# A change to a kernel

A Trainium2 kernel in Tile for eight cores. Each change is traced through the code before it is run; then its result is given, and at the end why.

## The reference

~~~python
import numpy as np
import jax
import jax.numpy as jnp
def _softmax(x, axis=-1):
    return jax.nn.softmax(x, axis=axis)
def _gelu(x):
    return jax.nn.gelu(x, approximate=True)
def _silu(x):
    return jax.nn.silu(x)
def _sigmoid(x):
    return jax.nn.sigmoid(x)
def _layernorm(x, axis=-1, eps=1e-05):
    m = jnp.mean(x, axis=axis, keepdims=True)
    v = jnp.var(x, axis=axis, keepdims=True)
    return (x - m) / jnp.sqrt(v + eps)
def _scatter_add(tgt, idx, src, axis=0):
    return tgt.at[idx].add(src)
def _segment_sum(src, seg, n):
    return jax.ops.segment_sum(src, seg, n)
kernel_name = 'mk_adaln_ffn_d1_seqx_r2_6b2e8a'
def setup_float32(seed: int=0):
    np.random.seed(seed)
    _w = jnp.asarray
    def _rec_inputs():
        import jax
        import jax.numpy as jnp
        _rk = jax.random.key(0)
        x = -0.000125 + 0.9999 * jax.random.normal(jax.random.fold_in(_rk, 1), (32, 128, 2048), jnp.float32)
        _lenS = 128 - jax.random.randint(jax.random.fold_in(_rk, 7), (32,), 0, max(1, 128 // 4) + 1, jnp.int32)
        _lenS2 = 128 - jax.random.randint(jax.random.fold_in(_rk, 8), (32,), 0, max(1, 128 // 4) + 1, jnp.int32)
        cond_128 = 0.0061147 + 1.02565 * jax.random.normal(jax.random.fold_in(_rk, 11), (32, 128), jnp.float32)
        return (x, cond_128)
    x, cond_128 = _rec_inputs()
    def _L0_cond_setup():
        import jax, jax.numpy as jnp
        import numpy as np
        K = 8
        T = 1.0
        D_EMBD = 128
        IN_C = 128
        OUT_C = 128
        BS = 32
        H = 2048
        HID = 128
        key = jax.random.key(0)
        ks = jax.random.split(key, 10)
        s = lambda fan_in: 1.0 / np.sqrt(fan_in)
        return {'x': jax.random.normal(ks[0], (BS, IN_C, H), dtype=jnp.float32), 'embedding': jax.random.normal(ks[1], (BS, D_EMBD), dtype=jnp.float32), 'W0': jax.random.normal(ks[2], (D_EMBD, HID), dtype=jnp.float32) * s(D_EMBD), 'b0': jnp.zeros((HID,), dtype=jnp.float32), 'W1': jax.random.normal(ks[3], (HID, HID), dtype=jnp.float32) * s(HID), 'b1': jnp.zeros((HID,), dtype=jnp.float32), 'W2': jax.random.normal(ks[4], (HID, K), dtype=jnp.float32) * s(HID), 'b2': jnp.zeros((K,), dtype=jnp.float32), 'weight': jax.random.normal(ks[5], (K, OUT_C, IN_C, 1), dtype=jnp.float32) * s(IN_C), 'bias_k': jax.random.normal(ks[6], (K, OUT_C), dtype=jnp.float32) * 0.1}
    _L0_cond_all = _L0_cond_setup()
    _L0_cond_in = {k: v for k, v in _L0_cond_all.items() if k in ('W0', 'b0', 'W1', 'b1', 'W2', 'b2', 'weight', 'bias_k')}
    del _L0_cond_all
    def _L0_ffn_setup():
        import jax, jax.numpy as jnp
        import numpy as np
        @jax.custom_vjp
        def ste_sign(w):
            return jnp.sign(w)
        def _ste_fwd(w):
            return (jnp.sign(w), w)
        def _ste_bwd(w, g):
            mask = ((w > -1) & (w < 1)).astype(g.dtype)
            return (g * mask,)
        ste_sign.defvjp(_ste_fwd, _ste_bwd)
        key = jax.random.key(0)
        k = jax.random.split(key, 6)
        B, S, H, O, E = (4, 1024, 2048, 2048, 8)
        return {'x': jax.random.normal(k[0], (B, S, H), dtype=jnp.float32), 'weight': jax.random.normal(k[1], (O, H), dtype=jnp.float32) * 0.02, 'bias': jax.random.normal(k[2], (O,), dtype=jnp.float32) * 0.02, 'gate_w': jax.random.normal(k[3], (E, H), dtype=jnp.float32) * 0.02, 'in_channel_scale': jax.random.normal(k[4], (E, H), dtype=jnp.float32), 'out_channel_scale': jax.random.normal(k[5], (E, O), dtype=jnp.float32)}
    _L0_ffn_all = _L0_ffn_setup()
    _L0_ffn_in = {k: v for k, v in _L0_ffn_all.items() if k in ('weight', 'bias', 'gate_w', 'in_channel_scale', 'out_channel_scale')}
    del _L0_ffn_all
    return {'x': x, 'cond_128': cond_128, 'L0_cond_W0': _L0_cond_in['W0'], 'L0_cond_b0': _L0_cond_in['b0'], 'L0_cond_W1': _L0_cond_in['W1'], 'L0_cond_b1': _L0_cond_in['b1'], 'L0_cond_W2': _L0_cond_in['W2'], 'L0_cond_b2': _L0_cond_in['b2'], 'L0_cond_weight': _L0_cond_in['weight'], 'L0_cond_bias_k': _L0_cond_in['bias_k'], 'L0_ffn_weight': _L0_ffn_in['weight'], 'L0_ffn_bias': _L0_ffn_in['bias'], 'L0_ffn_gate_w': _L0_ffn_in['gate_w'], 'L0_ffn_in_channel_scale': _L0_ffn_in['in_channel_scale'], 'L0_ffn_out_channel_scale': _L0_ffn_in['out_channel_scale']}
def reference_float32(x, cond_128, L0_cond_W0, L0_cond_b0, L0_cond_W1, L0_cond_b1, L0_cond_W2, L0_cond_b2, L0_cond_weight, L0_cond_bias_k, L0_ffn_weight, L0_ffn_bias, L0_ffn_gate_w, L0_ffn_in_channel_scale, L0_ffn_out_channel_scale):
    import jax
    import jax.numpy as jnp
    def _L0_cond_ref(x, embedding, W0, b0, W1, b1, W2, b2, weight, bias_k):
        import jax, jax.numpy as jnp
        import numpy as np
        K = 8
        T = 1.0
        D_EMBD = 128
        IN_C = 128
        OUT_C = 128
        BS = 32
        H = 2048
        HID = 128
        h = jax.nn.gelu(embedding @ W0 + b0, approximate=False)
        h = jax.nn.gelu(h @ W1 + b1, approximate=False)
        att = jax.nn.softmax((h @ W2 + b2) / T, axis=-1)
        agg_w = jnp.einsum('bk,koi->boi', att, weight[..., 0])
        agg_b = att @ bias_k
        out = jnp.einsum('boi,bih->boh', agg_w, x) + agg_b[:, :, None]
        return out
    def _L0_ffn_ref(x, weight, bias, gate_w, in_channel_scale, out_channel_scale):
        import jax, jax.numpy as jnp
        import numpy as np
        @jax.custom_vjp
        def ste_sign(w):
            return jnp.sign(w)
        def _ste_fwd(w):
            return (jnp.sign(w), w)
        def _ste_bwd(w, g):
            mask = ((w > -1) & (w < 1)).astype(g.dtype)
            return (g * mask,)
        ste_sign.defvjp(_ste_fwd, _ste_bwd)
        B, S, H = x.shape
        xf = x.reshape(-1, H)
        router_logits = xf @ gate_w.T
        routing = jax.nn.softmax(router_logits.astype(jnp.float32), axis=1).astype(x.dtype)
        in_scale = routing @ in_channel_scale
        out_scale = routing @ out_channel_scale
        wb = ste_sign(weight)
        out = xf * in_scale @ wb.T * out_scale + bias
        return out.reshape(B, S, -1)
    x = x + _L0_ffn_ref(_L0_cond_ref(x, cond_128, L0_cond_W0, L0_cond_b0, L0_cond_W1, L0_cond_b1, L0_cond_W2, L0_cond_b2, L0_cond_weight, L0_cond_bias_k), L0_ffn_weight, L0_ffn_bias, L0_ffn_gate_w, L0_ffn_in_channel_scale, L0_ffn_out_channel_scale)
    return x
_drawn_inputs = setup_float32
def setup_float32(seed=0):
    import zlib
    import numpy as np
    out = dict(_drawn_inputs(seed))
    spreads = {'L0_cond_b0': (0.0, 0.1), 'L0_cond_b1': (0.0, 0.1), 'L0_cond_b2': (0.0, 0.1)}
    factors = {'L0_ffn_bias': 6.988}
    for name, (base, spread) in spreads.items():
        noise = np.random.default_rng([zlib.crc32(name.encode()), seed]).standard_normal(out[name].shape)
        drawn = base * np.exp(spread * noise) if base else spread * noise
        out[name] = jnp.asarray(drawn.astype(out[name].dtype))
    for name, factor in factors.items():
        out[name] = (out[name] * factor).astype(out[name].dtype)
    return out
def setup_inputs():
    return {k: jnp.asarray(v).astype(jnp.bfloat16) for k, v in setup_float32(0).items()}
def reference(**inputs):
    out = reference_float32(**{k: v.astype(jnp.float32) for k, v in inputs.items()})
    return jax.tree.map(lambda v: v.astype(jnp.bfloat16), out)
~~~

## The kernel

This version passes the check below.

~~~python
import concourse.bass as bass
import concourse.tile as tile
from concourse import mybir
from concourse.masks import make_identity
from concourse.libnrt import PhysicalAddress
from concourse.kernels.custom_comms.operand import get_peer_info
from concourse.replica_groups import logical_to_physical_core_id
from contextlib import ExitStack
BF = mybir.dt.bfloat16
F32 = mybir.dt.float32
I8 = mybir.dt.int8
ACTF = mybir.ActivationFunctionType
ALU = mybir.AluOpType
AX = mybir.AxisListType
CORES = ("core_a", "core_b", "hbm")
def input_shard_spec():
    return {
        "x": (CORES, None, None),
        "cond_128": (CORES, None),
    }
def kernel(tc, ins, outs):
    nc = tc.nc
    out = outs[0].rearrange("b o h -> (b o) h")
    P = 128
    NB = 4
    H = 2048
    HC = H // P
    NJ = 4
    JW = 512
    SL = JW // 8
    E = 8
    NR = NJ * NB + 4
    NW = 8
    ND = 7
    G = 16
    HH = HC // 2
    x = ins["x"]
    W = ins["L0_ffn_weight"].rearrange("(j r q) h -> j r q h", j=NJ, r=8)
    ET = mybir.EngineType
    PE, POOL, ACT, DVE = ET.PE, ET.Pool, ET.Activation, ET.DVE
    with ExitStack() as ctx:
        const = ctx.enter_context(tc.tile_pool(name="const", bufs=1))
        work = ctx.enter_context(tc.tile_pool(name="work", bufs=2))
        ps_z = ctx.enter_context(tc.tile_pool(name="ps_z", bufs=2, space=bass.MemoryType.PSUM))
        ps_s = ctx.enter_context(tc.tile_pool(name="ps_s", bufs=2, space=bass.MemoryType.PSUM))
        ps_m = ctx.enter_context(tc.tile_pool(name="ps_m", bufs=4, space=bass.MemoryType.PSUM))
        recv = const.tile([P, NR - ND - NW - 1, 7, JW], BF, name="recv")
        rx = nc.dram_tensor("rx_rounds", [7, ND, P, JW], BF)
        wt = const.tile([P, NJ, 2, 8, HH * SL], BF, name="wt")
        wi = const.tile([P, NJ, 2, 8, HH * SL], I8, name="wi")
        wts = const.tile([P, NJ, HC, SL], I8, name="wts")
        T1 = wi[:, 0].rearrange("p h r f -> p (h r f)").bitcast(BF).rearrange("p (r f) -> p r f", r=8)
        T2 = wi[:, 1].rearrange("p h r f -> p (h r f)").bitcast(BF).rearrange("p (r f) -> p r f", r=8)
        T4 = wi[:, 2].rearrange("p h r f -> p (h r f)").bitcast(BF).rearrange("p (r f) -> p r f", r=8)
        cc = ctx.enter_context(tc.collective(replica_groups=[list(range(8))], sems=2 * NJ + NR + 1,
                                             shared_outs=[recv[:], rx[:], wt[:], wi[:]]))
        sched = ExitStack()
        sched.enter_context(tc.manual_schedule(engines={PE, POOL, ACT, DVE}))
        def ctile(shape, dt, name):
            return const.tile(shape, dt, name=name)
        def column(v):
            return v.rearrange("(d o) -> d o", o=1)
        embT = ctile([P, NB], BF, "embT")
        W0 = ctile([P, P], BF, "W0")
        W1 = ctile([P, P], BF, "W1")
        W2 = ctile([P, E], BF, "W2")
        b01 = ctile([P, 2], BF, "b01")
        b0f = ctile([P, 1], F32, "b0f")
        b1f = ctile([P, 1], F32, "b1f")
        zero = ctile([P, 1], F32, "zero")
        warm = ctile([P, 2], F32, "warm")
        b2Pf = ctile([P, 1], F32, "b2Pf")
        b2 = ctile([P, E], BF, "b2")
        wkP = ctile([P, E, P], BF, "wkP")
        bkP = ctile([P, P], BF, "bkP")
        wn = ctile([P, H], BF, "wn")
        xs = [ctile([P, H], BF, f"x{b}") for b in range(NB)]
        fb = ctile([P, H], BF, "fb")
        sc = ctile([P, H], BF, "sc")
        oc = ctile([P, JW], BF, "oc")
        ident = ctile([P, P], BF, "ident")
        ones = ctile([P, P], BF, "ones")
        scr = xs[3]
        nc.vector.memset(scr[:, 0:JW], 0.0)
        nc.vector.memset(zero[:], 0.0)
        nc.vector.memset(ones[:], 1.0 / G)
        nc.vector.memset(bkP[:], 0.0)
        nc.vector.memset(sc[:], 0.0)
        us = [ctile([P, HC, P], BF, f"yT{b}") for b in range(NB)]
        wnb = [wn[:], us[NB - 1][:].rearrange("p c t -> p (c t)")]
        def load_w(j, eng, pid):
            k = j % 2
            eng.dma_start(out=wnb[j // 2][k * SL:(k + 1) * SL, :],
                          in_=W[j, bass.ds(pid, 1), :, :].rearrange("r q h -> (r q) h"))
        def load_fb(c0, c1):
            nc.gpsimd.dma_start(out=fb[:, c0:c1], in_=ins["L0_ffn_bias"][c0:c1].rearrange("(o k) -> o k", o=1)
                                .broadcast_to([P, c1 - c0]))
        half = H // 2
        nc.sync.dma_start(out=embT[:], in_=ins["cond_128"].rearrange("b d -> d b"),
                          allow_slow_non_contiguous=True)
        nc.scalar.dma_start(out=W0[:], in_=ins["L0_cond_W0"][:, :])
        nc.sync.dma_start(out=b01[:, 0:1], in_=column(ins["L0_cond_b0"]), allow_slow_non_contiguous=True)
        nc.scalar.dma_start(out=W1[:], in_=ins["L0_cond_W1"][:, :])
        nc.scalar.activation(warm[:, 0:1], zero[:], ACTF.Gelu)
        nc.sync.dma_start(out=b01[:, 1:2], in_=column(ins["L0_cond_b1"]), allow_slow_non_contiguous=True)
        nc.scalar.dma_start(out=xs[0][:, 0:half], in_=x[0, :, 0:half])
        pid_s = nc.sync.partition_id()
        load_w(0, nc.sync, pid_s)
        nc.scalar.dma_start(out=wkP[:], in_=ins["L0_cond_weight"].rearrange("k (g e) i u -> (k g) e (i u)", e=E))
        nc.sync.dma_start(out=xs[0][:, half:H], in_=x[0, :, half:H])
        nc.sync.dma_start(out=xs[1][:], in_=x[1])
        nc.gpsimd.dma_start(out=W2[:], in_=ins["L0_cond_W2"][:, :])
        nc.gpsimd.dma_start(out=b2[:], in_=ins["L0_cond_b2"].rearrange("(o k) -> o k", o=1).broadcast_to([P, E]))
        make_identity(nc, ident[:])
        nc.gpsimd.dma_start(out=bkP[:].rearrange("(k g) o -> k g o", g=G)[:, 0, :], in_=ins["L0_cond_bias_k"][:, :])
        nc.gpsimd.dma_start(out=sc[96:96 + E, :], in_=ins["L0_ffn_gate_w"][:, :])
        nc.gpsimd.dma_start(out=sc[0:E, :], in_=ins["L0_ffn_in_channel_scale"][:, :])
        nc.gpsimd.dma_start(out=sc[32:32 + E, :], in_=ins["L0_ffn_in_channel_scale"][:, :])
        for j in range(NJ):
            nc.gpsimd.dma_start(out=oc[32 * j:32 * j + E, :], in_=ins["L0_ffn_out_channel_scale"][:, j * JW:(j + 1) * JW])
        rpad, rT = [], []
        for i in range(2):
            rpad.append(ctile([P, 4, 32], BF, f"rpad{i}"))
            nc.gpsimd.memset(rpad[i][:], 0.0)
        for b in range(NB):
            rT.append(ctile([P, P], BF, f"rT{b}"))
        ob = [ctile([P, 2 * JW], BF, f"ob{t}") for t in range(NB)]
        S1, S2 = (wn[:, k * HH * P:(k + 1) * HH * P].rearrange("p (c t) -> p c t", t=P) for k in range(2))
        S4 = ctile([P, HH, P], BF, "S4")[:]
        pid_p = nc.gpsimd.partition_id()
        nc.vector.tensor_copy(b0f[:], b01[:, 0:1])
        nc.vector.tensor_copy(b1f[:], b01[:, 1:2])
        mask = ctile([P, G], BF, "mask")
        maskf = ctile([P, G], F32, "maskf")
        nc.vector.reduce_sum(maskf[:], ident[:].rearrange("p (k g) -> p g k", g=G), axis=AX.X)
        nc.vector.tensor_copy(mask[:], maskf[:])
        b2k = ctile([P, E], F32, "b2k")
        nc.vector.reduce_sum(b2k[:], ident[:].rearrange("p (k g) -> p k g", g=G), axis=AX.X)
        nc.vector.tensor_tensor(b2k[:], b2k[:], b2[:], ALU.mult)
        nc.vector.reduce_sum(b2Pf[:], b2k[:], axis=AX.X)
        W2r = ctile([P, E, G], BF, "W2r")
        nc.vector.tensor_copy(W2r[:], W2[:].unsqueeze(2).broadcast_to([P, E, G]))
        wps = ps_z.tile([P, JW], F32, name="wps", tag="z")
        def warm_pe(n, cols=JW):
            for _ in range(n):
                nc.tensor.matmul(wps[:, 0:cols], scr[:, 0:P], scr[:, 0:cols], start=True, stop=True)
        def mtile(name):
            return ps_m.tile([P, 512], F32, name=name, tag="m")
        def stile(name, shape, dt):
            return ps_s.tile(shape, dt, name=name, tag="s")
        warm_pe(5)
        h1p = mtile("h1p")
        nc.tensor.matmul(h1p[:, 0:NB], W0[:], embT[:], start=True, stop=True)
        h1 = ctile([P, NB], BF, "h1")
        nc.scalar.activation(h1[:], h1p[:, 0:NB], ACTF.Gelu, bias=b0f[:, 0:1])
        warm_pe(1)
        h2p = mtile("h2p")
        nc.tensor.matmul(h2p[:, 0:NB], W1[:], h1[:], start=True, stop=True)
        h2 = ctile([P, NB], BF, "h2")
        nc.scalar.activation(h2[:], h2p[:, 0:NB], ACTF.Gelu, bias=b1f[:, 0:1])
        nc.scalar.activation(warm[:, 1:2], zero[:], ACTF.Exp)
        warm_pe(2)
        attp = mtile("attp")
        lgTp = mtile("lgTp")
        for b in range(NB):
            nc.tensor.matmul(attp[:, b * E:(b + 1) * E], h2[:, b:b + 1].broadcast_to([P, P]), W2[:],
                             start=True, stop=True)
        nc.tensor.matmul(lgTp[:, 0:NB], W2r[:].rearrange("p k g -> p (k g)"), h2[:], start=True, stop=True)
        lg = ctile([P, NB, E], F32, "lg")
        nc.vector.tensor_tensor(lg[:], attp[:, 0:NB * E].rearrange("p (b k) -> p b k", k=E),
                                b2[:].unsqueeze(1).broadcast_to([P, NB, E]), ALU.add)
        mx = ctile([P, NB], F32, "mx")
        nc.vector.reduce_max(mx[:], lg[:], axis=AX.X)
        lgT = ctile([P, NB], F32, "lgT")
        nc.vector.scalar_tensor_tensor(lgT[:], lgTp[:, 0:NB], b2Pf[:, 0:1], mx[:], op0=ALU.add, op1=ALU.subtract)
        exT = ctile([P, NB], BF, "exT")
        nc.scalar.activation(exT[:], lgT[:], ACTF.Exp)
        sel = ctile([P, NB, G], BF, "sel")
        nc.vector.tensor_tensor(sel[:], mask[:].unsqueeze(1).broadcast_to([P, NB, G]),
                                exT[:].unsqueeze(2).broadcast_to([P, NB, G]), ALU.mult)
        def transpose_w(j):
            k = j % 2
            wp = stile("wp", [P, HC, SL], BF)
            for c in range(HC):
                nc.tensor.transpose(wp[:, c, :], wnb[j // 2][k * SL:(k + 1) * SL, c * P:(c + 1) * P],
                                    ident[k * SL:(k + 1) * SL, k * SL:(k + 1) * SL])
            for hh in range(2):
                cs = slice(hh * HH, (hh + 1) * HH)
                nc.scalar.activation(wts[:, j, cs, :], wp[:, cs, :], ACTF.Sign)
        def transpose_w23(h8):
            wp = stile("wp", [P, 8, P], BF)
            for c8 in range(8):
                c = 8 * h8 + c8
                nc.tensor.transpose(wp[:, c8, :], wnb[1][:, c * P:(c + 1) * P], ident[:])
            for j in (2, 3):
                nc.scalar.activation(wts[:, j, 8 * h8:8 * h8 + 8, :], wp[:, :, (j - 2) * SL:(j - 1) * SL], ACTF.Sign)
        def gather_w(j, hh):
            sem = cc.sems[2 * j + hh]
            cc.remote_dma_broadcast_einops(wi[:, j, hh], wts[:, j, hh * HH:(hh + 1) * HH, :].rearrange("p c q -> p (c q)"),
                                           remote_sem=sem, repeat="R p f -> S p R f")
            cc.wait_inc(sem, 16, acquire=[wi[:, j, hh]])
        def conv(eng, j, *quarters):
            for k in quarters:
                f = slice((k % 2) * (HH * SL // 2), (k % 2 + 1) * (HH * SL // 2))
                (nc.scalar.copy if eng is nc.scalar else eng.tensor_copy)(wt[:, j, k // 2, :, f], wi[:, j, k // 2, :, f])
        warm_pe(3)
        smp = mtile("smp")
        nc.tensor.matmul(smp[:, 0:NB], ones[:], exT[:], start=True, stop=True)
        rs = ctile([P, NB], F32, "rs")
        nc.vector.reciprocal(rs[:], smp[:, 0:NB])
        awp = ps_z.tile([P, E, NB * G], F32, name="awp", tag="z")
        for e in range(E):
            nc.tensor.matmul(awp[:, e, :], wkP[:, e, :], sel[:].rearrange("p b g -> p (b g)"), start=True, stop=True)
        aws = [ctile([P, P], BF, f"aw{b}") for b in range(NB)]
        def agg_evac(b):
            nc.vector.tensor_scalar(aws[b][:].rearrange("p (g e) -> p e g", e=E),
                                    awp[:].rearrange("p e (b g) -> p e b g", g=G)[:, :, b, :],
                                    rs[:, b:b + 1], None, op0=ALU.mult)
        att = ctile([P, NB], BF, "att")
        nc.vector.tensor_tensor(att[:], exT[:], rs[:], ALU.mult)
        agg_evac(0)
        abp = mtile("abp")
        for b in range(NB):
            nc.tensor.matmul(abp[:, b * P:(b + 1) * P], att[:, b:b + 1].broadcast_to([P, P]), bkP[:],
                             start=True, stop=True)
        ab = ctile([P, NB, P], F32, "ab")
        nc.vector.tensor_copy(ab[:].rearrange("p b t -> p (b t)"), abp[:])
        agg_evac(1)
        transpose_w(0)
        gather_w(0, 0)
        gather_w(0, 1)
        load_w(1, nc.gpsimd, pid_p)
        nc.gpsimd.dma_start(out=xs[2][:], in_=x[2])
        load_fb(0, JW)
        load_w(2, nc.gpsimd, pid_p)
        load_w(3, nc.gpsimd, pid_p)
        conv(nc.gpsimd, 0, 0, 2)
        def gate_t():
            gTp = stile("gTp", [P, HC * E], BF)
            for c in range(HC):
                nc.tensor.transpose(gTp[:, c * E:(c + 1) * E], sc[96:96 + E, c * P:(c + 1) * P],
                                    ident[96:96 + E, 96:96 + E])
            nc.vector.tensor_copy(gT[:].rearrange("p c e -> p (c e)"), gTp[:])
        gT = ctile([P, HC, E], BF, "gT")
        def y_part(b, biased_from=2, qs=(0, 2, 1, 3)):
            yT = us[b]
            for q in qs:
                yp = mtile("yp")
                biased = q >= biased_from
                if biased:
                    nc.tensor.matmul(yp[:], att[:, b:b + 1].broadcast_to([P, P]),
                                     bkP[:].unsqueeze(1).broadcast_to([P, 4, P]),
                                     start=True, stop=False, skip_group_check=True)
                for c4 in range(4):
                    c = q * 4 + c4
                    nc.tensor.matmul(yp[:, c4 * P:(c4 + 1) * P], xs[b][:, c * P:(c + 1) * P], aws[b][:],
                                     start=not biased, stop=True, skip_group_check=True)
                dst = yT[:, q * 4:(q + 1) * 4, :]
                src = yp[:].rearrange("p (c t) -> p c t", t=P)
                if biased:
                    nc.scalar.copy(dst, src)
                else:
                    nc.vector.tensor_tensor(dst, src, ab[:, b, :].unsqueeze(1).broadcast_to([P, 4, P]), ALU.add)
        def route_part(b, split=False):
            yT = us[b]
            lp = stile("lp", [P, E], F32)
            order = [q * 4 + c4 for q in (0, 2, 1, 3) for c4 in range(4)]
            for n, c in enumerate(order):
                nc.tensor.matmul(lp[:], yT[:, c, :], gT[:, c, :], start=(n == 0), stop=(n == HC - 1))
            nm = work.tile([P, 1], F32, name="nm")
            nc.vector.tensor_reduce(nm[:], lp[:], axis=AX.X, op=ALU.max, negate=True)
            re = work.tile([P, E], F32, name="re")
            rsum = work.tile([P, 1], F32, name="rsum")
            nc.scalar.activation(re[:], lp[:], ACTF.Exp, bias=nm[:, 0:1], accum_out=rsum[:, 0:1])
            rrec = work.tile([P, 1], F32, name="rrec")
            def recip():
                nc.vector.reciprocal(rrec[:], rsum[:])
            def scale():
                nc.vector.tensor_scalar(rpad[b % 2][:, :, 0:E], re[:].unsqueeze(1).broadcast_to([P, 4, E]),
                                        rrec[:, 0:1], None, op0=ALU.mult)
            if split:
                return recip, scale
            recip()
            scale()
        def r_part(b):
            rTp = stile("rTp", [P, P], BF)
            nc.tensor.transpose(rTp[:], rpad[b % 2][:].rearrange("p a b -> p (a b)"), ident[:])
            nc.vector.tensor_copy(rT[b][:], rTp[:])
        def s_mm(b):
            sp = [mtile("sp") for _ in range(4)]
            for hf in range(2):
                for c4 in range(4):
                    for g in range(2):
                        c = hf * 8 + g * 4 + c4
                        nc.tensor.matmul(sp[hf * 2 + g][:, c4 * P:(c4 + 1) * P],
                                         sc[32 * g:32 * g + E, c * P:(c + 1) * P], rT[b][32 * g:32 * g + E, :],
                                         start=True, stop=True)
            return sp
        def u_mul(b, sp, q):
            cs = slice(4 * q, 4 * q + 4)
            nc.vector.tensor_tensor(us[b][:, cs, :], us[b][:, cs, :], sp[q][:].rearrange("p (c t) -> p c t", t=P),
                                    ALU.mult)
        def s_part(b):
            sp = s_mm(b)
            for q in range(4):
                u_mul(b, sp, q)
        def o_part(t, p):
            ops = [stile("op", [P, JW], F32) for _ in range(2)]
            for k in range(2):
                j = 2 * p + k
                nc.tensor.matmul(ops[k][:], rT[t][32 * j:32 * j + E, :], oc[32 * j:32 * j + E, :], start=True, stop=True)
            for k in range(2):
                nc.scalar.copy(ob[t][:, k * JW:(k + 1) * JW], ops[k][:])
        def oscale(t, cols):
            c0 = cols.start % (2 * JW)
            return ob[t][:, c0:c0 + cols.stop - cols.start]
        zst = []
        pending = []
        def evac():
            if not pending:
                return
            t, cols, zp, added = pending.pop(0)
            w = cols.stop - cols.start
            zo = xs[t][:, cols]
            if not added:
                nc.vector.tensor_tensor(zo, zo, fb[:, cols], ALU.add)
            zm = work.tile([P, JW], BF, name="zm")
            nc.vector.tensor_tensor(zm[:, 0:w], zp[:, 0:w], oscale(t, cols), ALU.mult)
            nc.vector.tensor_tensor(zo, zm[:, 0:w], zo, ALU.add)
            zst.append((t, cols, zo))
        def main(j, t, hooks=(), added=False, at=1, r0=0, r1=8):
            hooks = dict(hooks)
            w = (r1 - r0) * SL
            cols = slice(j * JW + r0 * SL, j * JW + r1 * SL)
            zp = ps_z.tile([P, 512], F32, name="zp", tag="z")
            wv = wt[:, j].rearrange("p h r (c q) -> p h c r q", q=SL)
            for k in range(4):
                for c in range(4 * k, 4 * k + 4):
                    nc.tensor.matmul(zp[:, 0:w].rearrange("p (r q) -> p r q", q=SL), us[t][:, c, :],
                                     wv[:, c // HH, c % HH, r0:r1], start=(c == 0), stop=(c == HC - 1))
                if k == at:
                    evac()
                for f, a in hooks.get(k, ()):
                    f(*a)
            if added:
                nc.vector.tensor_tensor(xs[t][:, cols], xs[t][:, cols], fb[:, cols], ALU.add)
            pending.append((t, cols, zp, added))
        def B(j, hh):
            return wt[:, j, hh]
        def sum_s(pair, part):
            A1, A2 = us[2 * pair], us[2 * pair + 1]
            lo, hi = slice(0, HH), slice(HH, HC)
            if part == 0:
                nc.vector.tensor_tensor(S1, A2[:, lo, :], A2[:, hi, :], ALU.add)
                nc.vector.tensor_tensor(S2, S1, A1[:, lo, :], ALU.subtract)
            else:
                nc.vector.tensor_tensor(S4, A1[:, hi, :], S2, ALU.subtract)
                nc.vector.tensor_tensor(A2[:, lo, :], A1[:, lo, :], A2[:, lo, :], ALU.subtract)
        def sum_t(p, which):
            jA, jB = 2 * p, 2 * p + 1
            o, a, b = {1: (T1, B(jB, 0), B(jA, 0)), 2: (T2, B(jB, 1), T1), 3: (B(jB, 0), B(jB, 1), B(jB, 0)),
                       4: (T4, B(jA, 1), T2)}[which]
            for h in range(2):
                r = slice(4 * h, 4 * h + 4)
                nc.vector.tensor_tensor(o[:, r], a[:, r], b[:, r], ALU.subtract)
        def add_bias(t, p):
            cols = slice(2 * p * JW, (2 * p + 2) * JW)
            nc.vector.tensor_tensor(xs[t][:, cols], xs[t][:, cols], fb[:, cols], ALU.add)
        def finish(t, cols, zin):
            w = cols.stop - cols.start
            zo = xs[t][:, cols]
            zm = work.tile([P, JW], BF, name="zm")
            nc.vector.tensor_tensor(zm[:, 0:w], zin, oscale(t, cols), ALU.mult)
            nc.vector.tensor_tensor(zo, zm[:, 0:w], zo, ALU.add)
            zst.append((t, cols, zo))
        def wino(pair, p, hooks=(), r0=0, r1=8):
            hooks = dict(hooks)
            ta, tb, jA, jB = 2 * pair, 2 * pair + 1, 2 * p, 2 * p + 1
            w = (r1 - r0) * SL
            colA = slice(jA * JW + r0 * SL, jA * JW + r1 * SL)
            colB = slice(jB * JW + r0 * SL, jB * JW + r1 * SL)
            X = ps_z.tile([P, 512], F32, name="zx", tag="z")
            Y, Z = mtile("zy"), mtile("zz")
            lo, hi = slice(0, HH), slice(HH, HC)
            P1 = work.tile([P, JW], F32, name="P1", bufs=1)
            U2 = work.tile([P, JW], F32, name="U2", bufs=1)
            U3 = work.tile([P, JW], F32, name="U3", bufs=1)
            ZF = work.tile([P, JW], F32, name="ZF", bufs=1)
            def add(o, i0, i1):
                nc.vector.tensor_tensor(o[:, 0:w], i0[:, 0:w], i1[:, 0:w], ALU.add)
            products = [(X, us[ta][:, lo], B(jA, 0)), (Y, S2, T2), (X, us[ta][:, hi], B(jA, 1)), (Z, S1, T1),
                        (Y, us[tb][:, lo], B(jB, 0)), (Z, S4, B(jB, 1)), (Y, us[tb][:, hi], T4)]
            for n, (acc, a, bm) in enumerate(products):
                bv = bm.rearrange("p r (c q) -> p c r q", q=SL)
                for c in range(HH):
                    nc.tensor.matmul(acc[:, 0:w].rearrange("p (r q) -> p r q", q=SL), a[:, c, :], bv[:, c, r0:r1],
                                     start=(n in (0, 1, 3) and c == 0), stop=(c == HH - 1), skip_group_check=True)
                if n == 0:
                    nc.scalar.copy(P1[:, 0:w], X[:, 0:w])
                elif n == 1:
                    add(U2, Y, P1)
                elif n == 2:
                    finish(ta, colA, X[:, 0:w])
                elif n == 4:
                    add(U3, Y, P1)
                    add(ZF, Z, U3)
                    finish(tb, colB, ZF[:, 0:w])
                elif n == 5:
                    add(ZF, Z, U2)
                    finish(ta, colB, ZF[:, 0:w])
                elif n == 6:
                    add(ZF, Y, P1)
                    finish(tb, colA, ZF[:, 0:w])
                for f, args in hooks.get(n, ()):
                    f(*args)
        gate_t()
        y_part(0)
        agg_evac(2)
        agg_evac(3)
        route_part(0)
        y_part(1, 0, (0, 1))
        warm_pe(1)
        r_part(0)
        s_part(0)
        warm_pe(3)
        conv(nc.scalar, 0, 1, 3)
        main(0, 0, {0: [(y_part, (1, 4, (2,)))], 1: [(y_part, (1, 4, (3,))), (transpose_w, (1,))],
                    2: [(route_part, (1,)), (y_part, (2, 2, (0, 2))), (r_part, (1,)), (y_part, (2, 2, (1, 3))),
                        (s_part, (1,)), (o_part, (0, 0))]})
        gather_w(1, 0)
        gather_w(1, 1)
        nc.gpsimd.dma_start(out=xs[3][:], in_=x[3])
        load_fb(JW, H)
        transpose_w23(0)
        gather_w(2, 0)
        gather_w(3, 0)
        conv(nc.gpsimd, 1, 0, 1)
        main(0, 1, {0: [(route_part, (2,))], 1: [(transpose_w23, (1,)), (r_part, (2,))], 2: [(s_part, (2,)), (o_part, (1, 0))]}, at=0)
        gather_w(2, 1)
        gather_w(3, 1)
        conv(nc.vector, 1, 2, 3)
        conv(nc.gpsimd, 2, 0, 1)
        main(0, 2, {0: [(y_part, (3, 4, (0, 1)))], 1: [(y_part, (3, 2, (2, 3)))], 3: [(route_part, (3,))]})
        main(1, 0, {0: [(r_part, (3,))], 1: [(s_part, (3,)), (o_part, (2, 0))]}, at=2)
        conv(nc.scalar, 2, 2, 3)
        main(1, 1, {0: [(o_part, (3, 0))]})
        main(0, 3)
        conv(nc.scalar, 3, 0, 1, 2, 3)
        main(1, 2, {0: [(sum_s, (0, 0))], 1: [(add_bias, (0, 1)), (add_bias, (1, 1))], 3: [(sum_s, (0, 1))]}, at=0)
        main(1, 3, {0: [(o_part, (0, 1)), (sum_t, (1, 1))], 2: [(sum_t, (1, 2)), (o_part, (1, 1))], 3: [(add_bias, (2, 1)), (add_bias, (3, 1))]}, at=0)
        sum_t(1, 3)
        evac()
        wino(0, 1, {0: [(sum_t, (1, 4))], 3: [(o_part, (2, 1))], 4: [(sum_s, (1, 0))], 5: [(o_part, (3, 1)), (sum_s, (1, 1))]})
        wino(1, 1, r0=0, r1=4)
        wino(1, 1, r0=4, r1=8)
        sched.close()
        for arm in tc.SwitchCoreId([mybir.EngineType.Pool, mybir.EngineType.SP], n=128):
            me = arm.logical % 8
            base = arm.logical - me
            free = cc.sems[2 * NJ + NR]
            at = lambda r: PhysicalAddress.from_phys(
                logical_to_physical_core_id(base + r, arm.node_id_4), node_id=arm.node_id_4)
            old = wt[:, 0:2].rearrange("p j h r f -> p (j h r f)")
            start, w0 = NR - NW, 7 * JW // 2
            spare = wi[:, 3].rearrange("p h r f -> p (h r f)").bitcast(BF)
            def land(r, w):
                if r < ND:
                    return rx[:, r, :, 0:w]
                if r < start - 1:
                    return recv[:, r - ND, :, 0:w].rearrange("p s f -> s p f")
                if r == start - 1:
                    return spare[:, 0:7 * w].rearrange("p (s f) -> s p f", s=7)
                k = (r - start) * w0
                return old[:, k:k + 7 * w].rearrange("p (s f) -> s p f", s=7)
            if me != 0:
                peer = get_peer_info(arm.pa, at(0))
                for r, (t, cols, zo) in enumerate(zst):
                    if r == start - 1:
                        back = get_peer_info(at(0), arm.pa).peer_dma_mask.bit_count()
                        cc.wait_inc(free, back, block_collective=True)
                    cc.remote_dma(land(r, cols.stop - cols.start)[me - 1], zo, remote_sem=cc.sems[2 * NJ + r],
                                  pid=peer.peer_pid, routing_id=peer.peer_routing_id,
                                  dma_engine_mask=peer.peer_dma_mask)
            else:
                cc.wait_entry_barrier(synchronizes=[recv[:], rx[:]])
                for s in range(1, 8):
                    peer = get_peer_info(arm.pa, at(s))
                    cc.remote_sem_update(free, pid=peer.peer_pid, routing_id=peer.peer_routing_id,
                                         dma_engine_mask=peer.peer_dma_mask, release=[wt[:, 0:2], wi[:, 3]])
                arm_order = ExitStack()
                arm_order.enter_context(tc.manual_schedule(engines={ET.SP}))
                tot = sum(get_peer_info(at(s), arm.pa).peer_dma_mask.bit_count() for s in range(1, 8))
                for r, (t, cols, zo) in enumerate(zst):
                    nc.sync.dma_start(out=out[t * P:(t + 1) * P, cols], in_=zo)
                    o4 = out.rearrange("(s t p) h -> s t p h", s=8, p=P)[1:8, t, :, cols]
                    src = land(r, cols.stop - cols.start)
                    cc.wait_inc(cc.sems[2 * NJ + r], tot, acquire=[src])
                    if r < ND:
                        nc.sync.dma_start(out=o4, in_=src)
                    else:
                        nc.sync.dma_start(out=o4.rearrange("s p h -> p s h"), in_=src.rearrange("s p h -> p s h"))
                arm_order.close()
~~~

## The check

Each version is built for the chip and then run in the instruction-level simulator with its race detector on. The run must end, and the outputs must be finite and agree with the reference within bounds. A version can fail by a data race, a semaphore race, a deadlock, NaN or inf, wrong values, a read of memory that it has not written, or a refusal by the build. The simulator fills memory that was never written with NaN and refuses most reads of bytes that still belong to an earlier tile. Tile gives a tile its slot at its first write; tiles of one tag take their slots in the order in which the code first writes them, while other ready work may be reordered; a deadlock over slots is found when the kernel is built.

## Change 1, to the kernel above

~~~diff
--- before.py
+++ after.py
@@ -388,29 +388,30 @@
             ZF = work.tile([P, JW], F32, name="ZF", bufs=1)
             def add(o, i0, i1):
                 nc.vector.tensor_tensor(o[:, 0:w], i0[:, 0:w], i1[:, 0:w], ALU.add)
-            products = [(X, us[ta][:, lo], B(jA, 0)), (Y, S2, T2), (X, us[ta][:, hi], B(jA, 1)), (Z, S1, T1),
-                        (Y, us[tb][:, lo], B(jB, 0)), (Z, S4, B(jB, 1)), (Y, us[tb][:, hi], T4)]
+            products = [(X, us[ta][:, lo], B(jA, 0)), (Y, S2, T2), (X, us[ta][:, hi], B(jA, 1)),
+                        (Y, us[tb][:, lo], B(jB, 0)), (Z, S1, T1), (Y, us[tb][:, hi], T4), (Z, S4, B(jB, 1))]
             for n, (acc, a, bm) in enumerate(products):
                 bv = bm.rearrange("p r (c q) -> p c r q", q=SL)
                 for c in range(HH):
                     nc.tensor.matmul(acc[:, 0:w].rearrange("p (r q) -> p r q", q=SL), a[:, c, :], bv[:, c, r0:r1],
-                                     start=(n in (0, 1, 3) and c == 0), stop=(c == HH - 1), skip_group_check=True)
+                                     start=(n in (0, 1, 4) and c == 0), stop=(c == HH - 1), skip_group_check=True)
                 if n == 0:
                     nc.scalar.copy(P1[:, 0:w], X[:, 0:w])
                 elif n == 1:
                     add(U2, Y, P1)
                 elif n == 2:
                     finish(ta, colA, X[:, 0:w])
+                elif n == 3:
+                    add(U3, Y, P1)
                 elif n == 4:
-                    add(U3, Y, P1)
                     add(ZF, Z, U3)
                     finish(tb, colB, ZF[:, 0:w])
                 elif n == 5:
+                    add(ZF, Y, P1)
+                    finish(tb, colA, ZF[:, 0:w])
+                elif n == 6:
                     add(ZF, Z, U2)
                     finish(ta, colB, ZF[:, 0:w])
-                elif n == 6:
-                    add(ZF, Y, P1)
-                    finish(tb, colA, ZF[:, 0:w])
                 for f, args in hooks.get(n, ()):
                     f(*args)
         gate_t()
@@ -440,17 +441,17 @@
         gather_w(3, 1)
         conv(nc.vector, 1, 2, 3)
         conv(nc.gpsimd, 2, 0, 1)
-        main(0, 2, {0: [(y_part, (3, 4, (0, 1)))], 1: [(y_part, (3, 2, (2, 3)))], 3: [(route_part, (3,))]})
-        main(1, 0, {0: [(r_part, (3,))], 1: [(s_part, (3,)), (o_part, (2, 0))]}, at=2)
+        main(0, 2, {0: [(y_part, (3, 4, (0, 1)))], 1: [(y_part, (3, 2, (2, 3))), (conv, (nc.scalar, 3, 0))],
+                    3: [(route_part, (3,)), (o_part, (2, 0))]})
+        conv(nc.scalar, 3, 1)
+        main(1, 0, {1: [(r_part, (3,))]}, at=0)
         conv(nc.scalar, 2, 2, 3)
-        main(1, 1, {0: [(o_part, (3, 0))]})
-        main(0, 3)
-        conv(nc.scalar, 3, 0, 1, 2, 3)
-        main(1, 2, {0: [(sum_s, (0, 0))], 1: [(add_bias, (0, 1)), (add_bias, (1, 1))], 3: [(sum_s, (0, 1))]}, at=0)
-        main(1, 3, {0: [(o_part, (0, 1)), (sum_t, (1, 1))], 2: [(sum_t, (1, 2)), (o_part, (1, 1))], 3: [(add_bias, (2, 1)), (add_bias, (3, 1))]}, at=0)
-        sum_t(1, 3)
+        main(1, 1, {0: [(s_part, (3,)), (o_part, (3, 0)), (conv, (nc.scalar, 3, 2, 3))]}, at=2)
+        main(0, 3, {2: [(sum_t, (1, 1))]}, at=0)
+        main(1, 2, {0: [(sum_s, (0, 0))], 1: [(add_bias, (0, 1)), (add_bias, (1, 1))], 2: [(sum_t, (1, 2))], 3: [(sum_s, (0, 1))]}, at=0)
+        main(1, 3, {0: [(o_part, (0, 1)), (sum_t, (1, 3))], 2: [(sum_t, (1, 4)), (o_part, (1, 1))]}, at=0)
         evac()
-        wino(0, 1, {0: [(sum_t, (1, 4))], 3: [(o_part, (2, 1))], 4: [(sum_s, (1, 0))], 5: [(o_part, (3, 1)), (sum_s, (1, 1))]})
+        wino(0, 1, {1: [(add_bias, (2, 1))], 3: [(o_part, (2, 1)), (add_bias, (3, 1))], 4: [(sum_s, (1, 0))], 5: [(o_part, (3, 1))], 6: [(sum_s, (1, 1))]})
         wino(1, 1, r0=0, r1=4)
         wino(1, 1, r0=4, r1=8)
         sched.close()
~~~

### Trace

1. The hunks.
 - `products`: the pair (Y, tb lo, B(jB,0)) moves ahead of (Z, S1, T1), and (Y, tb hi, T4) ahead of (Z, S4, B(jB,1)). The start set becomes `(0, 1, 4)`. It touches PSUM tags z and m.
 - Drains: `add(U3, Y, P1)` moves to n=3, tb colA to n=5, ta colB to n=6. It touches work tiles U2, U3, ZF and the order of `zst`.
 - Main schedule: conv of j=3 is split and brought forward; `o_part(2,0)`, `r_part(3)`, `s_part(3)` and the `at` values move. It touches wi, wt, ob, us[3], tags s, m, z.
 - `sum_t` 1 to 4 move into main(0,3), main(1,2) and main(1,3). They touch T1, T2, T4 (bytes of wi 0, 1, 2) and B(3,0).
 - `wino(0,1)` hooks: both `add_bias` calls move in, and `sum_s(1,1)` goes from n=5 to n=6.

2. Does the new product order compute the same sums? n=0 puts M1 in X and `nc.scalar.copy(P1...)` takes it. n=1 puts S2·T2 in Y and U2 = Y+P1. n=2 completes X, which gives ta colA. n=3 adds tb lo·B(jB,0) to Y and U3 = Y+P1. n=4 starts Z with S1·T1, and ZF = Z+U3 is tb colB. n=5 adds tb hi·T4 to Y, and Y+P1 is tb colA. n=6 adds S4·B(jB,1) to Z, and Z+U2 is ta colB. Before, tb colA held S2T2 + tb lo·B + tb hi·T4 + P1, and ta colB held S1T1 + S4·B + U2. The terms are the same.

3. Does `start=(n in (0, 1, 4) and c == 0)` open each group once? X opens at 0, Y at 1, Z at 4, and 2, 3, 5, 6 accumulate. A start clears the bits of a whole bank over the written quadrants (the Trainium skill, PSUM page), but X, Y and Z are separate bank-sized tiles, so Z's start at n=4 leaves Y's bits set for n=5. Reads in mid-group are tracked: n=3 into Y must follow the U2 add, n=5 the U3 add, n=6 the ZF add that reads Z. Each of those adds is traced before the matmul that follows it.

4. Can the changed order of `zst` break a landing? Mains give r=0..7, `wino(0,1)` gives r=8..11 at width 512, and the two half calls give r=12..19 at width 256: 20 entries = NR. Only the (t, cols) inside each group of four are permuted, with equal widths. Sender and receiver both enumerate the same list, and each takes `t`, `cols` from it. r=11 lands in `spare`, 7*512 = 3584 of 4096 elements. Consistent.

5. Are the quarters of j=3 there before use? `gather_w(3, 0)` with its `acquire=[wi[:, j, hh]]` is traced before main(0,1), and `gather_w(3, 1)` before main(0,2). Conv quarter 0 runs in main(0,2) at k=1, quarter 1 after that main, quarters 2 and 3 in main(1,1) at k=0. `sum_t(1,1)` in main(0,3) reads B(3,0) (quarters 0, 1) and B(2,0) (gpsimd conv). `sum_t(1,2)` in main(1,2) reads B(3,1) (quarters 2, 3). `sum_t(1,4)` reads B(2,1), converted by `conv(nc.scalar, 2, 2, 3)` before main(1,1). Every writer is traced earlier.

6. Can ACT now hang on a remote arrival? The conv of (3,0) stands in the ACT stream before route_part(3)'s Exp. It needs every core to send (3,0), which needs the Sign writes of `transpose_w23(0)`, issued on ACT before main(0,1), and Pool reaching that gather. Pool's earlier gathers send only Signs from transposes 0, 1 and 23(0). The second half needs `transpose_w23(1)`, in main(0,1), also ahead. No send depends on work behind the conv, so there is no cycle.

7. Do T1, T2, T4 overwrite int8 data still to be read? T1 lies on wi 0, whose convs ran before main(0,0). T2 lies on wi 1, read by the gpsimd and vector convs before main(0,2). T4 lies on wi 2, read by convs before main(1,1), while T4 is written in main(1,3). Order of sums: 1 reads the original B(3,0), 2 reads T1, 3 then overwrites B(3,0), 4 reads T2. Run order is 1, 2, 3, 4. Mains use only j=0 and 1, so the in-place B(3,0) disturbs none of them.

8. Is `ob` right at each evacuation? main(0,2)'s result drains in main(1,0) at k=0; `o_part(2,0)` is traced in main(0,2) at k=3 and its rT[2] comes from main(0,1). main(1,0) drains in main(1,1) at k=2 with ob[0]. main(1,1) drains in main(0,3) at k=0. main(0,3) drains in main(1,2) at k=0, after `o_part(3,0)` in main(1,1). main(1,2) drains in main(1,3) at k=0. For p=1, `o_part(0,1)` and `(1,1)` come in main(1,3), after ob[0] and ob[1] had their last j=1 reads. `o_part(2,1)` and `(3,1)` sit in the wino, after the explicit `evac()`. All hold.

9. Does main(0,3) use a scaled us[3]? r_part(3) is in main(1,0) at k=1, s_part(3) in main(1,1) at k=0, main(0,3) comes later. `lp` for b=3 reads the unscaled yT in main(0,2) at k=3, before that. rpad[1] was last read by r_part(1) in main(0,0).

10. Slots. Tag s has 2: lp(3), op, op in main(0,2) at k=3. The second op needs lp(3) released by the DVE max and the ACT Exp; both are queued ahead of the op copies, and neither needs the ops. Then rTp(3), waiting on an ACT copy already queued; then op, op of (3,0), waiting on rTp's DVE copy. Tag z has 2: main(1,0) needs main(0,1) drained, which occurs in main(0,2) at k=1; main(1,1) needs main(0,2) drained in main(1,0) at k=0; main(0,3) needs main(1,0) drained in main(1,1) at k=2; later ones follow at k=0. Tag m has 4: s_mm(3) takes four once the yp tiles of b=3 are read, and Y, Z later take two. In PE order Y is written first (n=1) and Z next (n=4). No cycle.

11. Winograd operands under moved hooks: `sum_s(1,0)` after n=4 overwrites S1 and S2, last read at n=4 and n=1. `sum_s(1,1)` overwrites S4 after n=6, its new last use; left at n=5 it would have destroyed S4, but the hook moved along. It also needs S2 of pair 1, written at n=4. us[2] and us[3] have no main left. `add_bias(2,1)` and `(3,1)` run once each, at n=1 and n=3, before `wino(1,1)` finishes those columns; PE's reads of xs[2] and xs[3] in y_part are long past.

12. Work tiles with bufs=1: the next wino's P1 copy on ACT waits for the n=5 add, and U2's rewrite waits for the n=6 add; both come earlier on DVE and depend on no later ACT work. The new hook tuples unpack properly: `(conv, (nc.scalar, 3, 2, 3))` calls conv with quarters 2 and 3. Engines and operand memories are unchanged in kind.

13. Weighing: no fault was found. The riskiest new access is the rewrite of S4 beside the product that moved to n=6; it is closed by `6: [(sum_s, (1, 1))]`. The next is the early ACT conv of wi 3, closed by the gather's acquire traced before main(0,1). The forecast is a pass.

Verdict before the run: it passes the check (chance of passing: 90 in 100).

### Result

The version passed the check.

## Why change 1 passed

A near version gave wrong values:

~~~text
AssertionError: relative error 4.818634e-01 > 2e-2
assert 0.48186341599484667 < 0.02
~~~

From that version to this one:

~~~diff
--- before.py
+++ after.py
@@ -452,5 +452,5 @@
         main(1, 3, {0: [(o_part, (0, 1)), (sum_t, (1, 3))], 2: [(sum_t, (1, 4)), (o_part, (1, 1))]}, at=0)
         evac()
-        wino(0, 1, {1: [(add_bias, (2, 1))], 3: [(o_part, (2, 1)), (add_bias, (3, 1))], 4: [(sum_s, (1, 0))], 5: [(o_part, (3, 1)), (sum_s, (1, 1))]})
+        wino(0, 1, {1: [(add_bias, (2, 1))], 3: [(o_part, (2, 1)), (add_bias, (3, 1))], 4: [(sum_s, (1, 0))], 5: [(o_part, (3, 1))], 6: [(sum_s, (1, 1))]})
         wino(1, 1, r0=0, r1=4)
         wino(1, 1, r0=4, r1=8)
~~~

The access that decides this change is S4. `products` now puts `(Z, S4, B(jB, 1))` last, at n=6, while `sum_s(1,1)` rewrites S4 for pair 1 through `nc.vector.tensor_tensor(S4, A1[:, hi, :], S2, ALU.subtract)`. Hooks run after their product is traced, so `6: [(sum_s, (1, 1))]` places the rewrite after the last pair-0 read.

The near version differs only in leaving `sum_s(1,1)` at n=5. There the n=6 product multiplied pair 1's S4 by B(3,1) for pair 0 and fed it to `finish(ta, colB, ZF[:, 0:w])`. Tile derives its dependencies from the traced order, so the early rewrite was ordered, not raced. The values stayed finite and wrong, which fits `relative error 4.818634e-01 > 2e-2`. The message names no buffer, but the one differing line moves only `sum_s(1,1)`, which writes S4 and the low half of us[3], and of these the n=6 product reads only S4.

The rest keeps its algebra: Y still gathers S2·T2, then the B(jB,0) term, then T4; Z starts at n=4 through `(0, 1, 4)`, when U3 already exists; U2 is held until n=6. S1 and S2 are last read at n=4 and n=1, so `sum_s(1,0)` after n=4 is safe. The deciding rule, that a shared buffer's rewrite must be traced after its last read, comes from the code and Tile's trace-order dependencies. The pass is the simulator's; the chip was not run.

The trace in hindsight. The forecast was right. Step 11 decided it: it placed S4's last read at n=6 and foresaw that the hook "left at n=5 it would have destroyed S4", which the near run bears out. Step 6 overstates in "No send depends on work behind the conv": most of the final `cc.remote_dma` sends carry `zo` produced after that conv. What closes the question is that the gathers (3,0) and (3,1), which the converts await, need from ACT only work queued ahead of those converts. Recounts hold: 8 + 4 + 8 = 20 entries of `zst`, and 7*512 = 3584 of 4096 elements in `spare`. The pass settles the slot and arrival doubts of steps 6 and 10 for the simulator.

To carry over. When products in a loop are reordered and hooks keyed by product number rewrite their operands, recompute the last read of each shared buffer and check that its rewriting hook comes after it. Tile orders a misplaced rewrite faithfully, so wrong values appear and not a race.
